# A change to a kernel

A Trainium2 kernel in raw Bass. Each change is traced through the code before it is run; then its result is given, and at the end why.

## The inputs

From the reference program:

~~~python
kernel_name = 'mk_conv_attn_hybrid_d2_conv_nchw384_68fdc5'
~~~

The reference program's inputs, by name, type and shape:

~~~text
x: float32 [4, 384, 32, 32]
L0_conv_x_proj_weight: float32 [4, 44, 384]
L0_conv_dt_projs_weight: float32 [4, 384, 12]
L0_conv_dt_projs_bias: float32 [4, 384]
L0_conv_A_logs: float32 [1536, 16]
L0_conv_Ds: float32 [1536]
L0_conv_ln_weight: float32 [384]
L0_conv_ln_bias: float32 [384]
L1_attn_Wq: float32 [384, 384]
L1_attn_Wk: float32 [384, 384]
L1_attn_Wv: float32 [384, 384]
L1_ffn_gate_w: float32 [384, 4]
L1_ffn_gate_b: float32 [4]
L1_ffn_w1: float32 [4, 384, 1536]
L1_ffn_b1: float32 [4, 1536]
L1_ffn_w2: float32 [4, 1536, 384]
L1_ffn_b2: float32 [4, 384]
~~~

## The kernel

This version passes the check below. Parts that the changes do not touch are left out, as marked.

~~~python
from contextlib import ExitStack
import concourse.bass as bass
from concourse import mybir
F32 = mybir.dt.float32
BF16 = mybir.dt.bfloat16
ALU = mybir.AluOpType
ACT = mybir.ActivationFunctionType
AX = mybir.AxisListType
P = 128
NB, C, HH, WW = 4, 384, 32, 32
L = HH * WW
CT = C // P
HALF = 512
NH = L // HALF
K, N, R = 4, 16, 12
BC = 2 * N
TT = L // P
NE, HID = 4, 4 * C
PAIRS = HID // (2 * P)
GROUP = C // 32
EPS = 1e-5
MASKED = -1e30
RING = 3
SCALE = float(C) ** -0.5
DTB, ALOG, DSK, LNW, LNB, CHAN = 0, K, K + K * N, 2 * K + K * N, 2 * K + K * N + 1, 2 * K + K * N + 2
def build(nc, x, xpw, dtw, chan, wqkv, gate_w, gate_b, b1, b2, wpk, gmat, lower, out):
    with ExitStack() as ctx:
        def sb(name, shape, dt=F32):
            return ctx.enter_context(nc.sbuf_tensor(name, shape, dt))
        def sem(name):
            return ctx.enter_context(nc.semaphore(name))
# ... lines 32 to 40 left out
        acc = sb("acc", [P, CT, L])
# ... lines 42 to 54 left out
        ident = sb("ident", [P, P])
# ... lines 56 to 77 left out
        ps = ctx.enter_context(nc.psum_tensor("ps", [P, 8 * HALF], F32))
        def banks(a, n=1):
            return ps[:, a * HALF:(a + n) * HALF]
        PB, PM, PH, PY = 0, 2, 3, 5
        PO = 7
        BLOCKS = [(j, o) for j in range(CT) for o in range(CT) if abs(j - o) <= 1]
# ... lines 84 to 102 left out
        x_full = sem("x_loaded")
        xres_full = sem("residual_loaded")
        gn_step = sem("gn_step")
        gm_full = sem("group_blocks_loaded")
        gn_rstd = sem("gn_rstd")
        u_ready = sem("u_normed")
        acc_init = sem("acc_started")
        misc_full = sem("misc_full")
        misc_free = sem("misc_free")
        split_step = sem("split_step")
        sp_exp = sem("softplus_exp")
        sp_ln = sem("softplus_log")
        sp_corr = sem("softplus_corrected")
        sp_one = sem("softplus_rounded")
        dt_full = sem("dt_full")
        dt_read = sem("dt_read")
        dt_abs = sem("dt_abs")
        dt_dve = sem("dt_step_vector")
        dt_pool = sem("dt_step_gpsimd")
        dtu_dve = sem("dtu_vector")
        dtu_pool = sem("dtu_gpsimd")
        b_full = sem("b_row_full")
        dbu_done = sem("dbu_done")
        da_done = sem("da_done")
        scan_done = sem("scan_done")
        hc_done = sem("hc_done")
        acc_done = sem("acc_done")
        ln_mean = sem("ln_mean")
        ln_cent = sem("ln_centred")
        ln_sq = sem("ln_squared")
        ln_var = sem("ln_var")
        ln_log = sem("ln_log")
        ln_rstd = sem("ln_rstd")
        ln_out = sem("ln_out")
        ssm_act = sem("ssm_activated")
        x1_ssm = sem("x1_from_scan")
        wq_full = sem("wqkv_loaded")
        kv_full = sem("kv_full")
        kv_copy = sem("kv_copied")
        q_full = sem("q_full")
        q_copy = sem("q_copied")
        s_full = sem("scores_full")
        sm_step = sem("softmax_step")
        p_exp = sem("probs_exp")
        p_norm = sem("probs_normed")
        pt_full = sem("probs_turned")
        pt_copy = sem("probs_copied")
        o_full = sem("attn_out_full")
        x1_attn = sem("x1_from_attention")
        g_full = sem("gate_scores_full")
        g_step = sem("gate_step")
        g_exp = sem("gate_exp")
        g_norm = sem("gate_normed")
        g_turn = sem("gate_turned")
        g_copy = sem("gate_copied")
        b2_load = sem("second_biases_loaded")
        b2_full = sem("b2_full")
        b2_add = sem("b2_added")
        w_full = [sem(f"weights_loaded_{i}") for i in range(RING)]
        pair_used = sem("pair_used")
        l1_full = sem("hidden_full")
        gelu_done = sem("gelu_done")
        sel_copy = sem("expert_row_selected")
        gbc_full = sem("gate_row_full")
        gbc_copy = sem("gate_row_copied")
        y_read = sem("expert_out_read")
        x1_ffn = sem("x1_from_experts")
        out_done = sem("out_stored")
        CONST_LOADS = 6
        GN_STEPS, SPLIT_STEPS, GATE_STEPS = 12, 6, 14
        MISC_K = NH + 2 * N
        AHEAD = N - 6
        GN_K = 1
        T_NORM, T_KV, T_TILE, T_GATE = 3, 5, 7, 16
        SIDE = T_GATE + 5
        KV = TT + CT * NH
        E_B = NE * NH
        PAIRS_B = E_B * PAIRS
        block = ctx.enter_context(nc.Block())
        def is_int(i, value):
            return isinstance(i, int) and i == value
        def first_of_all(b, k):
            return is_int(b, 0) and k == 0
        def following(b, k):
            if k + 1 < K:
                return b, k + 1
            return None if is_int(b, NB - 1) else (b + 1, 0)
        def c_use(b, k, n):
            late = n - (AHEAD + 1) if isinstance(n, int) else 0
            halves = min(max(late, 0), NH) if following(b, k) else 0
            sums = 0 if is_int(b, NB - 1) else 2 if k > GN_K else max(late - NH, 0) if k == GN_K else 0
            return b * (K * MISC_K + 2) + n * 2 + (2 + k * MISC_K + NH + halves + sums)
        def rows_use(b, k, s):
            if first_of_all(b, k):
                return 2 + s
            return (c_use(b, k - 1, AHEAD + 1 + s) if k else c_use(b - 1, K - 1, AHEAD + 1 + s)) + 2
        def sums_use(b, stat):
            return stat if is_int(b, 0) else c_use(b - 1, GN_K, AHEAD + 3 + stat) + 2
        def pairs_at(m):
            def before(m):
                return min(m - SIDE + (m // 8 - SIDE // 8), PAIRS_B)
            assert before(K * N - 1) < before(K * N) == PAIRS_B
            return range(before(m), before(m + 1))
        def rev(ap, k):
            return ap[:, ::-1] if k >= 2 else ap
        def by_rows(ap, k):
            return ap.rearrange("p (w h) -> p h w", w=WW) if k % 2 else ap.rearrange("p (h w) -> p h w", w=WW)
        def rows(ap):
            return ap.rearrange("p (h w) -> p h w", w=WW)
        @block.sync
        def _(sp):
# ... lines 214 to 222 left out
            def image(b):
                return x[bass.ds(b, 1)].rearrange("b (t p) l -> p (b t) l", p=P)
            def experts(b, e0, e1):
                with sp.Fori(e0, e1) as e:
                    for chunk in range(NH):
                        for p in range(PAIRS):
                            sp.wait_ge(pair_used, (b * NE + e) * (NH * PAIRS) + (chunk * PAIRS + p + 1))
                            sp.dma_start(ring[:, p % RING, :],
                                         wpk[bass.ds(e * PAIRS + p, 1)].rearrange("g p n -> p (g n)")
                                         ).then_inc(w_full[p % RING], 16)
            def attention_weights(b):
                sp.wait_ge(pair_used, b * PAIRS_B + RING)
                sp.dma_start(wq_sb, wqkv.rearrange("(t p) m n -> p t m n", p=P)).then_inc(wq_full, 16)
            def residual(b):
                sp.dma_start(spare[:], image(b)).then_inc(xres_full, 16)
            def store(b):
                sp.wait_ge(x1_ffn, b * E_B + (E_B + 1))
                sp.dma_start(out[bass.ds(b, 1)].rearrange("b (t p) l -> p (b t) l", p=P), x1[:]).then_inc(out_done, 16)
            def beside(b):
                attention_weights(b - 1)
                sp.wait_ge(q_full, (b - 1) * TT + TT)
                sp.dma_start(b2_sb, b2).then_inc(b2_load, 16)
                sp.wait_ge(g_copy, b)
                if is_int(b, NB - 1):
                    residual(b)
                else:
                    group_blocks()
                    sp.dma_start(spare[:], image(b + 1)).then_inc(x_full, 16)
                experts(b - 1, 0, NE)
                if not is_int(b, NB - 1):
                    sp.wait_ge(u_ready, (b + 1) * CT + CT)
                    residual(b)
                store(b - 1)
            def group_blocks():
                sp.dma_start(gm_w, gmat.rearrange("g p n -> p g n")).then_inc(gm_full, 16)
# ... lines 258 to 275 left out
        def _(pool):
# ... lines 277 to 290 left out
            def image(b):
                for k in range(K):
# ... lines 293 to 295 left out
                    pool.wait_ge(sp_corr, kk * CT + 2)
                    pool.tensor_tensor(step, step, dbu[:, 1, :], ALU.add).then_inc(dt_pool, 1)
                    pool.wait_ge(dt_pool, kk * 2 + 1)
                    pool.tensor_tensor(d, d, step, ALU.add).then_inc(dt_pool, 1)
                    pool.wait_ge(dt_pool, kk * 2 + 2)
                    pool.tensor_tensor(step, d, u[:, 1, :], ALU.mult).then_inc(dtu_pool, 1)
                    def products(n, par):
                        for j in range(CT):
                            if j == 0:
                                pool.wait_ge(misc_free, c_use(b, k, n) + 3)
                            pool.wait_ge(scan_done, (kk * N + n) * CT + (CT + j + 1))
                            pool.tensor_tensor(h[:, j, :], h[:, j, :], cbc[:, par, :], ALU.mult).then_inc(hc_done, 1)
                    with pool.Fori(0, AHEAD, 2) as n:
                        products(n, 0)
# ... lines 310 to 316 left out
        def _(act):
# ... lines 318 to 321 left out
            def norm_squares(c, src, sq):
                for j in range(CT):
                    act.wait_ge(ln_cent, c * CT + (j + 1))
                    act.activation(sq[:, j, :], src[:, j, :], ACT.Square).then_inc(ln_sq, 1)
            def norm_rstd(c, r):
                act.wait_ge(ln_var, c + 1)
                act.activation(r, banks(PH, 2), ACT.Ln, bias=eps_c[:, 0:1]).then_inc(ln_log, 1)
                act.wait_ge(ln_log, c + 1)
                act.activation(r, r, ACT.Exp, scale=-0.5).then_inc(ln_rstd, 1)
            def group_mean(b):
                act.wait_ge(misc_full, sums_use(b, 0) + 1)
                act.activation(gmean[:], banks(PM)[:, 0:CT], ACT.Copy).then_inc(misc_free, 1)
            def group_rstd(b):
                act.wait_ge(misc_full, sums_use(b, 1) + 1)
                act.activation(gvar[:], banks(PM)[:, 0:CT], ACT.Ln, bias=eps_c[:, 0:1]).then_inc(misc_free, 1)
                act.wait_ge(misc_free, sums_use(b, 1) + 2)
                act.activation(grstd[:], gvar[:], ACT.Exp, scale=-0.5).then_inc(gn_rstd, 1)
            def copy_rows(b, k, s):
                if s == 0:
                    act.wait_ge(split_step, (b * K + k) * SPLIT_STEPS + 1)
                act.wait_ge(misc_full, rows_use(b, k, s) + 1)
                act.activation(xd[0:3 * BC + R, s * HALF:(s + 1) * HALF], banks(PM)[0:3 * BC + R, :],
                               ACT.Copy).then_inc(misc_free, 1)
            def step_tile(b, k, j):
                kk = b * K + k
                if not first_of_all(b, k):
                    act.wait_ge(da_done, kk * (N * CT) + (j + 1 - CT))
                act.wait_ge(dt_full, kk * CT + (j + 1))
                act.activation(dt[:, j, :], banks(PB, 2), ACT.Identity,
                               bias=ch[:, j, DTB + k:DTB + k + 1]).then_inc(dt_read, 1)
            def step_exp(b, k, j):
                kk = b * K + k
                act.wait_ge(dt_read, kk * CT + (j + 1))
                act.activation(tmp[:, j, :], dt[:, j, :], ACT.Abs).then_inc(dt_abs, 1)
                act.wait_ge(dt_abs, kk * CT + (j + 1))
                act.activation(tmp[:, j, :], tmp[:, j, :], ACT.Exp, scale=-1.0).then_inc(sp_exp, 1)
            def steps(b, k):
                kk = b * K + k
                step_exp(b, k, 0)
                for j in range(1, CT):
                    step_tile(b, k, j)
                    step_exp(b, k, j)
                c_row(b, k, 0, 0)
                act.wait_ge(dbu_done, kk * (N * CT) + 1)
                for j in range(CT):
                    act.wait_ge(sp_exp, kk * CT + (j + 1))
                    act.activation(dtu[:, j, :], tmp[:, j, :], ACT.Ln, bias=one_c[:, 0:1]).then_inc(sp_ln, 1)
                act.wait_ge(sp_corr, kk * CT + CT)
# ... lines 370 to 379 left out
            def c_half(b, k, n, par, s):
                if s == 0 and not (first_of_all(b, k) and isinstance(n, int) and n == 0):
                    act.wait_ge(hc_done, ((b * K + k) * N + n - 1) * CT + 1)
                act.wait_ge(misc_full, c_use(b, k, n) + (s + 1))
                act.activation(by_rows(cbc[:, par, :], k)[:, s * (HH // NH):(s + 1) * (HH // NH), :],
                               rows(banks(PM)), ACT.Copy).then_inc(misc_free, 1)
            def decays(b, k, n):
                after = following(b, k) if isinstance(n, int) else None
# ... lines 388 to 400 left out
            def state(b, k, n, par):
                decays(b, k, n)
                if not is_int(n, N - 1):
                    c_row(b, k, n + 1, 1 - par)
            def c_row(b, k, n, par):
                for s in range(NH):
                    c_half(b, k, n, par, s)
            def scan_gelu(b):
                for j in range(CT):
                    act.wait_ge(ln_out, b * (3 * CT) + (j + 1))
                    act.activation(x1[:, j, :], x1[:, j, :], ACT.Gelu, scale=ch[:, j, LNW:LNW + 1],
                                   bias=ch[:, j, LNB:LNB + 1]).then_inc(ssm_act, 1)
            def kv_copies(b, i0, i1):
                for i in range(i0, i1):
                    act.wait_ge(kv_full, b * KV + (i + 1))
                    src = banks(PH + i % 2)
                    if i < TT:
                        act.activation(vv[:, i, :], src[:, 0:C], ACT.Copy).then_inc(kv_copy, 1)
                    else:
                        o, s = (i - TT) // NH, (i - TT) % NH
                        act.activation(kt[:, o, s * HALF:(s + 1) * HALF], src, ACT.Copy).then_inc(kv_copy, 1)
            def q_tile(b, i):
                act.wait_ge(q_full, b * TT + (i + 1))
                act.activation(qt[:], banks(PH)[:, 0:C].rearrange("p (t n) -> p t n", t=CT), ACT.Copy).then_inc(q_copy, 1)
            def probs(b, i):
                w = (i + 1) * P
                act.wait_ge(sm_step, b * (3 * TT) + 3 * (i + 1))
                if i >= 2:
                    act.wait_ge(pt_full, b * TT + (i - 1))
                act.activation(prob[i % 2][:, 0:w], banks(PY, 2)[:, 0:w], ACT.Exp, scale=SCALE,
                               bias=nbias[:, i % 2:i % 2 + 1], accum_out=rsum[:, i % 2:i % 2 + 1]).then_inc(p_exp, 1)
            def turned(b, i):
                w = (i + 1) * P
                act.wait_ge(pt_full, b * TT + (i + 1))
                if i >= 1:
                    act.wait_ge(o_full, b * TT + i)
                act.activation(pt[:, 0:w], banks(PH, 2)[:, 0:w], ACT.Copy).then_inc(pt_copy, 1)
            def gate_exp(b):
                act.wait_ge(g_step, b * GATE_STEPS + 3)
                act.activation(gp, gs, ACT.Exp).then_inc(g_exp, 1)
            def gate_rows(b):
                act.wait_ge(g_turn, b + 1)
                act.activation(gt, banks(PY, 2)[0:NE, :], ACT.Copy).then_inc(g_copy, 1)
            def gate_row(b, q):
                if q % PAIRS != 1:
                    return
                ec = q // PAIRS
                act.wait_ge(gbc_full, b * E_B + (ec + 1))
                act.activation(gbc[:], banks(PY), ACT.Copy).then_inc(gbc_copy, 1)
# ... lines 450 to 459 left out
            def side(b, m):
                if m == 0:
                    norm_squares(b * 3, x1, tmp)
                if m == 1:
                    norm_rstd(b * 3, t1)
                if m == 2:
                    scan_gelu(b)
                if m == T_NORM:
                    norm_squares(b * 3 + 1, xln, tmp)
                if m == T_NORM + 1:
                    norm_rstd(b * 3 + 1, rstd)
                if m == T_KV:
                    kv_copies(b, 0, TT)
                if m == T_KV + 1:
                    kv_copies(b, TT, KV)
                i = m - T_TILE
                if 1 <= i <= TT:
                    turned(b, i - 1)
                if 0 <= i < TT:
                    probs(b, i)
                if 0 <= i + 1 < TT:
                    q_tile(b, i + 1)
                if m == T_GATE:
                    norm_squares(b * 3 + 2, xln, spare)
                if m == T_GATE + 1:
                    norm_rstd(b * 3 + 2, rstd)
                if m == T_GATE + 2:
                    gate_exp(b)
                if m == T_GATE + 3:
                    gate_rows(b)
            def beside(b):
                for k in range(K):
                    for n in range(N):
                        m = k * N + n
                        if m < SIDE:
                            state(b, k, n, n % 2)
                            side(b - 1, m)
                            continue
                        decays(b, k, n)
                        for i, q in enumerate(pairs_at(m)):
                            activate(b - 1, q)
                            if i == 0 and n < N - 1:
                                c_row(b, k, n + 1, 1 - n % 2)
                            gate_row(b - 1, q)
            group_mean(0)
            group_rstd(0)
            copy_rows(0, 0, 0)
            copy_rows(0, 0, 1)
            step_tile(0, 0, 0)
            steps(0, 0)
            for k in range(K):
                state(0, k, 0, 0)
                state(0, k, 1, 1)
                with act.Fori(2, AHEAD, 2) as n:
                    state(0, k, n, 0)
                    state(0, k, n + 1, 1)
                for n in range(AHEAD, N):
                    state(0, k, n, n % 2)
            with act.Fori(1, NB - 1) as b:
                beside(b)
            beside(NB - 1)
            for m in range(SIDE):
                side(NB - 1, m)
            for q in range(PAIRS_B):
                activate(NB - 1, q)
                gate_row(NB - 1, q)
        @block.vector
        def _(dve):
            for s in (x1_ssm, split_step, dtu_dve, misc_free, hc_done, gelu_done, dbu_done, y_read, x1_ffn, out_done):
                dve.sem_inc(s, 1)
            dve.sem_inc(scan_done, CT)
            dve.sem_inc(acc_done, CT)
            dve.sem_inc(pair_used, RING)
            dve.wait_ge(c_exp, 1)
            dve.tensor_scalar(nega, nega, -1.0, None, ALU.mult).then_inc(c_dve, 1)
            dve.tensor_reduce(dsum[:], ch[:, :, DSK:DSK + K], AX.X, ALU.add).then_inc(c_dve, 1)
            dve.wait_ge(c_dve, 2)
            def norm_centre(c, src, dst, bank):
                dve.wait_ge(ln_mean, c + 1)
                for j in range(CT):
                    dve.tensor_tensor(dst[:, j, :], src[:, j, :], banks(bank, 2), ALU.subtract).then_inc(ln_cent, 1)
            def norm_scale(c, dst, r):
                dve.wait_ge(ln_rstd, c + 1)
                for j in range(CT):
                    dve.tensor_tensor(dst[:, j, :], dst[:, j, :], r, ALU.mult).then_inc(ln_out, 1)
            def channel_stats(b, src):
                g0 = b * GN_STEPS
                dve.wait_ge(x_full, b * 16 + 16)
                for j in range(CT):
                    for s in range(NH):
                        dve.bn_stats(bn[:, j, s, :], src[:, j, s * HALF:(s + 1) * HALF]).then_inc(gn_step, 1)
                dve.wait_ge(gn_step, g0 + 6)
                dve.memset(gvar[:], 0.0)
                for j in range(CT):
                    dve.bn_aggr(mv[:, j, :], bn[:, j, :, :]).then_inc(gn_step, 1)
            def spread(b):
                g0 = b * GN_STEPS
                dve.wait_ge(misc_free, sums_use(b, 0) + 2)
                dve.tensor_tensor(gvar[:], mv[:, :, 0], gmean[:], ALU.subtract).then_inc(gn_step, 1)
                dve.wait_ge(gn_step, g0 + 10)
                dve.tensor_tensor(gvar[:], gvar[:], gvar[:], ALU.mult).then_inc(gn_step, 1)
                dve.wait_ge(gn_step, g0 + 11)
                dve.tensor_tensor(mv[:, :, 1], mv[:, :, 1], gvar[:], ALU.add).then_inc(gn_step, 1)
            def norm_image(b, src):
                dve.wait_ge(gn_rstd, b + 1)
                for j in range(CT):
                    dve.tensor_scalar(u[:, j, :], src[:, j, :], gmean[:, j:j + 1], grstd[:, j:j + 1],
                                      ALU.subtract, ALU.mult).then_inc(u_ready, 1)
            def start_sum(b):
                for j in range(CT):
                    dve.wait_ge(u_ready, b * CT + (j + 1))
                    dve.tensor_scalar(acc[:, j, :], u[:, j, :], dsum[:, j:j + 1], None, ALU.mult).then_inc(acc_init, 1)
            def split_rows(b, k):
                s0 = (b * K + k) * SPLIT_STEPS
                S, rows3 = bcs[:, k % 2, :], 3 * BC
                rest = dbu[:, 0, :]
                done = 0 if first_of_all(b, k) else N - AHEAD - 4
                dve.wait_ge(scan_done, (b * K + k) * (N * CT) + (1 - done) * CT)
                dve.wait_ge(misc_free, rows_use(b, k, NH - 1) + 2)
# ... lines 579 to 589 left out
            def correction(b, k, j):
                kk = b * K + k
                dve.wait_ge(scan_done, kk * (N * CT) + CT)
                dve.wait_ge(sp_exp, kk * CT + (j + 1))
                dve.tensor_scalar(dt[:, j, :], dt[:, j, :], 0.0, None, ALU.max)
                dve.tensor_scalar(dbu[:, j, :], tmp[:, j, :], 1.0, -1.0, ALU.add, ALU.add).then_inc(sp_one, 1)
                dve.wait_ge(sp_one, kk * CT + (j + 1))
                dve.tensor_tensor(dbu[:, j, :], tmp[:, j, :], dbu[:, j, :], ALU.subtract).then_inc(sp_corr, 1)
            def steps(b, k):
                kk = b * K + k
                for i, j in enumerate((0, 2)):
                    d, step = dt[:, j, :], dtu[:, j, :]
                    dve.wait_ge(sp_ln, kk * CT + (j + 1))
                    dve.wait_ge(sp_corr, kk * CT + (j + 1))
                    dve.tensor_tensor(step, step, dbu[:, j, :], ALU.add).then_inc(dt_dve, 1)
                    dve.wait_ge(dt_dve, kk * 4 + (2 * i + 1))
                    dve.tensor_tensor(d, d, step, ALU.add).then_inc(dt_dve, 1)
                    dve.wait_ge(dt_dve, kk * 4 + (2 * i + 2))
                    dve.tensor_tensor(step, d, u[:, j, :], ALU.mult).then_inc(dtu_dve, 1)
            def inputs(b, k, n, first=False):
                g = (b * K + k) * N + n
                for j in range(CT):
                    if first:
                        if j == 1:
                            dve.wait_ge(dtu_pool, (b * K + k) + 1)
                        else:
                            dve.wait_ge(dtu_dve, (b * K + k) * 2 + (j // 2 + 2))
                    if j == 0:
                        dve.wait_ge(b_full, g + 1)
                    dve.wait_ge(scan_done, g * CT + (j + 1))
                    dve.tensor_tensor(by_rows(dbu[:, j, :], k), rows(dtu[:, j, :]), rows(banks(PB, 2)),
                                      ALU.mult).then_inc(dbu_done, 1)
            def scans(b, k, n):
                g = (b * K + k) * N + n
                for j in range(CT):
                    dve.wait_ge(da_done, g * CT + (j + 1))
                    dve.wait_ge(dbu_done, g * CT + (j + 2))
                    dve.wait_ge(acc_done, g * CT + (j + 1))
                    dve.tensor_tensor_scan(rev(h[:, j, :], k), rev(da[:, j, :], k), rev(dbu[:, j, :], k),
                                           0.0, ALU.mult, ALU.add).then_inc(scan_done, 1)
            def sums(b, k, n):
                g = (b * K + k) * N + n
                for j in range(CT):
                    if k == 0 and is_int(n, 0):
                        dve.wait_ge(acc_init, b * CT + (j + 1))
                    dve.wait_ge(hc_done, g * CT + (j + 2))
                    dve.tensor_tensor(rows(acc[:, j, :]), rows(acc[:, j, :]), by_rows(h[:, j, :], k),
                                      ALU.add).then_inc(acc_done, 1)
            def slot(b, k, n, side):
                after = following(b, k)
                more = not is_int(b, NB - 1)
                scans(b, k, n)
                side(0)
                if after and n == AHEAD and k == K - 1:
                    dve.wait_ge(dtu_pool, b * K + K)
                    dve.wait_ge(dtu_dve, b * (2 * K) + (2 * K + 1))
                    norm_image(b + 1, spare)
                if after and n == AHEAD + 3:
                    split_rows(*after)
                if n + 1 < N:
                    inputs(b, k, n + 1)
                side(1)
                if after and n == N - 1:
                    correction(*after, 0)
                    correction(*after, 1)
                sums(b, k, n)
                if more and k == GN_K and n == AHEAD + 1:
                    channel_stats(b + 1, spare)
                if more and k == GN_K and n == AHEAD + 3:
                    spread(b + 1)
                if after and n == N - 1:
                    correction(*after, 2)
                    steps(*after)
                side(2)
            def scan_residual(b):
                dve.wait_ge(xres_full, b * 16 + 16)
                for j in range(CT):
                    dve.wait_ge(ssm_act, b * CT + (j + 1))
                    dve.tensor_tensor(x1[:, j, :], x1[:, j, :], spare[:, j, :], ALU.add).then_inc(x1_ssm, 1)
            def maximum(b, i):
                w, s0, r = (i + 1) * P, b * (3 * TT), i % 2
                sc = banks(PY, 2)
                dve.wait_ge(s_full, b * TT + (i + 1))
                dve.tensor_tensor(sc[:, i * P:w], sc[:, i * P:w], tri[:], ALU.add).then_inc(sm_step, 1)
                dve.wait_ge(sm_step, s0 + (3 * i + 1))
                dve.tensor_reduce(rmax[:, r:r + 1], sc[:, 0:w], AX.X, ALU.max).then_inc(sm_step, 1)
                dve.wait_ge(sm_step, s0 + (3 * i + 2))
                dve.tensor_scalar(nbias[:, r:r + 1], rmax[:, r:r + 1], -SCALE, None, ALU.mult).then_inc(sm_step, 1)
            def weights(b, i):
                w, r = (i + 1) * P, i % 2
                dve.wait_ge(p_exp, b * TT + (i + 1))
                dve.reciprocal(rinv[:, r:r + 1], rsum[:, r:r + 1]).then_inc(p_norm, 1)
                dve.wait_ge(p_norm, b * (2 * TT) + (2 * i + 1))
                dve.tensor_scalar(prob[r][:, 0:w], prob[r][:, 0:w], rinv[:, r:r + 1], None, ALU.mult).then_inc(p_norm, 1)
            def attended(b, i):
                dve.wait_ge(o_full, b * TT + (i + 1))
                t = x1[:, :, i * P:(i + 1) * P]
                dve.tensor_tensor(t, t, banks(PO)[:, 0:C].rearrange("p (t n) -> p t n", t=CT),
                                  ALU.add).then_inc(x1_attn, 1)
            def each(ap):
                return ap.unsqueeze(2).broadcast_to([P, TT, NE])
            def gate(b):
                g0 = b * GATE_STEPS
                count = [0]
                def step(ins):
                    count[0] += 1
                    ins.then_inc(g_step, 1)
                    dve.wait_ge(g_step, g0 + count[0])
                dve.wait_ge(g_full, b + 1)
                step(dve.tensor_tensor(gs, banks(PO)[:, 0:TT * NE].rearrange("p (t e) -> p t e", e=NE),
                                       gb_sb[:].unsqueeze(1).broadcast_to([P, TT, NE]), ALU.add))
                step(dve.tensor_reduce(gr, gs, AX.X, ALU.max))
                step(dve.tensor_tensor(gs, gs, each(gr), ALU.subtract))
                dve.wait_ge(g_exp, b + 1)
                step(dve.tensor_reduce(gr, gp, AX.X, ALU.add))
                step(dve.reciprocal(gi, gr))
                step(dve.tensor_tensor(gp, gp, each(gi), ALU.mult))
# ... lines 707 to 720 left out
            def second_biases(b):
                for i in range(CT * NH):
                    dve.wait_ge(b2_full, b * (CT * NH) + (i + 1))
                    t = x1[:, i // NH, (i % NH) * HALF:(i % NH + 1) * HALF]
                    dve.tensor_tensor(t, t, banks(PH + i % 5), ALU.add).then_inc(b2_add, 1)
            def expert_out(b, ec):
                g = b * E_B + ec
# ... lines 728 to 730 left out
                dve.tensor_tensor(ytmp[:], banks(PY, CT).rearrange("p (t n) -> p t n", t=CT),
                                  gbc[:].unsqueeze(1).broadcast_to([P, CT, HALF]), ALU.mult).then_inc(y_read, 1)
                dve.wait_ge(y_read, g + 2)
                chunk = ec % NH
                t = x1[:, :, chunk * HALF:(chunk + 1) * HALF]
                dve.tensor_tensor(t, t, ytmp[:], ALU.add).then_inc(x1_ffn, 1)
            def side(b, m, part, scan=True):
                i = m - T_TILE
                if part == 1:
                    if 0 <= i < TT:
                        maximum(b, i)
                    if m == 0:
                        dve.wait_ge(out_done, b * 16 + 1)
                        norm_centre(b * 3, acc, x1, PY)
                        if scan:
                            dve.wait_ge(ln_cent, b * (3 * CT) + CT)
                            start_sum(b + 1)
                    if m == T_NORM:
                        norm_centre(b * 3 + 1, x1, xln, PY)
                    if m == T_GATE:
                        norm_centre(b * 3 + 2, x1, xln, PY)
                if part == 2:
                    if m == 1:
                        norm_scale(b * 3, x1, t1)
                    if m == 2:
                        scan_residual(b)
                    if m == T_NORM + 1:
                        norm_scale(b * 3 + 1, xln, rstd)
                    if 0 <= i < TT:
                        weights(b, i)
                    if 1 <= i <= TT:
                        attended(b, i - 1)
                    if m == T_GATE + 1:
                        norm_scale(b * 3 + 2, xln, rstd)
                    if m == T_GATE + 2:
                        gate(b)
                    if m == T_GATE + 4:
                        second_biases(b)
            def experts(b, m):
                for q in pairs_at(m):
                    if q > PAIRS and q % PAIRS == 1:
                        expert_out(b, q // PAIRS - 1)
            def beside(b):
                for k in range(K):
                    for n in range(N):
                        m = k * N + n
                        if m < SIDE:
                            slot(b, k, n, lambda part: side(b - 1, m, part))
                        else:
                            slot(b, k, n, lambda part: experts(b - 1, m) if part == 0 else None)
                        if after_last(b, k, n):
                            continue
                        if n == N - 1:
                            inputs(*following(b, k), 0, True)
                expert_out(b - 1, E_B - 1)
            def after_last(b, k, n):
                return n == N - 1 and following(b, k) is None
            channel_stats(0, u)
            spread(0)
            norm_image(0, u)
            start_sum(0)
            split_rows(0, 0)
            for j in range(CT):
                correction(0, 0, j)
            steps(0, 0)
            inputs(0, 0, 0, True)
            for k in range(K):
                with dve.Fori(0, AHEAD) as n:
                    scans(0, k, n)
                    inputs(0, k, n + 1)
                    sums(0, k, n)
                for n in range(AHEAD, N):
                    slot(0, k, n, lambda part: None)
                inputs(*following(0, k), 0, True)
            with dve.Fori(1, NB - 1) as b:
                beside(b)
            beside(NB - 1)
            for m in range(SIDE):
                for part in range(3):
                    side(NB - 1, m, part, False)
            for ec in range(E_B):
                expert_out(NB - 1, ec)
        @block.tensor
        def _(pe):
            pe.wait_ge(c_load, 16 * CONST_LOADS)
            pe.wait_ge(c_pool, 6)
            def over_channels(bank, src):
                for s in range(NH):
                    for j in range(CT):
                        mm = pe.matmul(banks(bank + s), mean_w[:], src[:, j, s * HALF:(s + 1) * HALF],
                                       start=(j == 0), stop=(j == CT - 1))
                return mm
            def norm_mean(bank, src):
                over_channels(bank, src).then_inc(ln_mean, 1)
            def norm_var(c, sq):
                pe.wait_ge(ln_sq, c * CT + CT)
                over_channels(PH, sq).then_inc(ln_var, 1)
            def group_sums(b, stat):
                if stat == 0:
# ... lines 830 to 832 left out
                for o in range(CT):
                    near = [j for j in range(CT) if (j, o) in BLOCKS]
                    for j in near:
                        mm = pe.matmul(banks(PM)[:, o:o + 1], gm_w[:, BLOCKS.index((j, o)), :],
                                       mv[:, j, stat:stat + 1], start=(j == near[0]), stop=(j == near[-1]))
                mm.then_inc(misc_full, 1)
            def make_rows(b, k, s):
                if k == 0:
                    pe.wait_ge(u_ready, b * CT + CT)
                pe.wait_ge(misc_free, rows_use(b, k, s) + 1)
                for j in range(CT):
                    mm = pe.matmul(banks(PM)[0:3 * BC + R, :], xpw_sb[:, j, k, :],
                                   u[:, j, s * HALF:(s + 1) * HALF], start=(j == 0), stop=(j == CT - 1))
                mm.then_inc(misc_full, 1)
            def step_tile(b, k, j):
                kk = b * K + k
                if j == 0:
                    pe.wait_ge(misc_free, rows_use(b, k, NH - 1) + 2)
                    pe.wait_ge(dbu_done, kk * (N * CT) + 1)
                else:
                    pe.wait_ge(dt_read, kk * CT + j)
                for s in range(NH):
                    mm = pe.matmul(banks(PB + s), dtw_sb[:, k, j * P:(j + 1) * P],
                                   xd[3 * BC:3 * BC + R, s * HALF:(s + 1) * HALF], start=True, stop=True)
                mm.then_inc(dt_full, 1)
            def b_row(b, k, n):
                kk = b * K + k
                S = bcs[0:3 * BC, k % 2, :]
                pe.wait_ge(split_step, kk * SPLIT_STEPS + (SPLIT_STEPS + 1))
                if isinstance(n, int) and n == 0:
                    pe.wait_ge(dt_read, kk * CT + CT)
                else:
                    pe.wait_ge(dbu_done, (kk * N + n) * CT + 1)
                for s in range(NH):
                    mm = pe.matmul(banks(PB + s), sel[0:3 * BC, bass.ds(n, 1), :].rearrange("p a n -> p (a n)"),
                                   S[:, s * HALF:(s + 1) * HALF], start=True, stop=True)
                mm.then_inc(b_full, 1)
            def c_half(b, k, n, s):
                pe.wait_ge(misc_free, c_use(b, k, n) + (s + 1))
                pe.matmul(banks(PM), sel[0:3 * BC, bass.ds(n + N, 1), :].rearrange("p a n -> p (a n)"),
                          bcs[0:3 * BC, k % 2, s * HALF:(s + 1) * HALF], start=True, stop=True).then_inc(misc_full, 1)
            def state_rows(b, k, n):
                b_row(b, k, n)
                c_half(b, k, n, 0)
                c_half(b, k, n, 1)
            def next_direction(b, k, n):
                after = following(b, k)
                if after and n - AHEAD in range(NH):
                    make_rows(*after, n - AHEAD)
                if k == GN_K and not is_int(b, NB - 1):
                    if n == AHEAD + 2:
                        group_sums(b + 1, 0)
                    if n == AHEAD + 3:
                        group_sums(b + 1, 1)
                if after and n == N - 2:
                    step_tile(*after, 0)
            def before_slot(b, k, n):
                if n < N - 1:
                    b_row(b, k, n + 1)
                elif following(b, k):
                    step_tile(*following(b, k), 1)
            def between(b, k, n):
                if n < N - 1:
                    c_half(b, k, n + 1, 0)
                    c_half(b, k, n + 1, 1)
                elif following(b, k):
                    step_tile(*following(b, k), 2)
                    state_rows(*following(b, k), 0)
            def kv_groups(b, i0, i1):
                for i in range(i0, i1):
                    if i >= 2:
                        pe.wait_ge(kv_copy, b * KV + (i - 1))
                    for c in range(CT):
                        if i < TT:
                            mm = pe.matmul(banks(PH + i % 2)[:, 0:C], xln[:, c, i * P:(i + 1) * P],
                                           wq_sb[:, c, 2, :], start=(c == 0), stop=(c == CT - 1))
                        else:
                            o, s = (i - TT) // NH, (i - TT) % NH
                            mm = pe.matmul(banks(PH + i % 2), wq_sb[:, c, 1, o * P:(o + 1) * P],
                                           xln[:, c, s * HALF:(s + 1) * HALF], start=(c == 0), stop=(c == CT - 1))
                    mm.then_inc(kv_full, 1)
            def q_tile(b, i):
                if i == 0:
# ... lines 916 to 918 left out
                for o in range(CT):
                    for c in range(CT):
                        mm = pe.matmul(banks(PH)[:, o * P:(o + 1) * P], wq_sb[:, c, 0, o * P:(o + 1) * P],
                                       xln[:, c, i * P:(i + 1) * P], start=(c == 0), stop=(c == CT - 1))
                mm.then_inc(q_full, 1)
            def scores(b, i):
                w = (i + 1) * P
                if i == 0:
                    pe.wait_ge(kv_copy, b * KV + KV)
                else:
                    pe.wait_ge(p_exp, b * TT + i)
                pe.wait_ge(q_copy, b * TT + (i + 1))
                for a in range(0, w, HALF):
                    z = min(w, a + HALF)
                    for c in range(CT):
                        mm = pe.matmul(banks(PY, 2)[:, a:z], qt[:, c, :], kt[:, c, a:z],
                                       start=(c == 0), stop=(c == CT - 1))
                mm.then_inc(s_full, 1)
            def turn(b, i):
                pe.wait_ge(p_norm, b * (2 * TT) + (2 * i + 2))
                if i + 1 < TT:
                    pe.wait_ge(q_copy, b * TT + (i + 2))
                for s in range(i + 1):
                    mm = pe.transpose(banks(PH, 2)[:, s * P:(s + 1) * P], prob[i % 2][:, s * P:(s + 1) * P], ident[:])
                mm.then_inc(pt_full, 1)
            def attend(b, i):
                if i >= 1:
                    pe.wait_ge(x1_attn, b * TT + i)
                pe.wait_ge(pt_copy, b * TT + (i + 1))
                for o in range(CT):
                    for s in range(i + 1):
                        mm = pe.matmul(banks(PO)[:, o * P:(o + 1) * P], vv[:, s, o * P:(o + 1) * P],
                                       pt[:, s * P:(s + 1) * P], start=(s == 0), stop=(s == i))
                mm.then_inc(o_full, 1)
            def gate_scores(b):
                pe.wait_ge(ln_out, b * (3 * CT) + 3 * CT)
                for t in range(TT):
                    for c in range(CT):
                        mm = pe.matmul(banks(PO)[:, t * NE:(t + 1) * NE], xln[:, c, t * P:(t + 1) * P], gw_sb[:, c, :],
                                       start=(c == 0), stop=(c == CT - 1))
                mm.then_inc(g_full, 1)
            def gate_turn(b):
                pe.wait_ge(g_norm, b * 2 + 2)
                for t in range(TT):
                    mm = pe.transpose(banks(PY, 2)[0:NE, t * P:(t + 1) * P], gp[:, t, :], ident[:])
                mm.then_inc(g_turn, 1)
            def second_biases(b):
                pe.wait_ge(g_copy, b + 1)
                pe.wait_ge(b2_load, b * 16 + 16)
                for i in range(CT * NH):
                    if i == 5:
                        pe.wait_ge(b2_add, b * (CT * NH) + 1)
                    pe.matmul(banks(PH + i % 5), b2_sb[:, i // NH * P:(i // NH + 1) * P],
                              gt[:, (i % NH) * HALF:(i % NH + 1) * HALF], start=True, stop=True).then_inc(b2_full, 1)
            def side(b, m):
                if m == 0:
                    pe.wait_ge(acc_done, b * (K * N * CT) + (K * N * CT + CT))
                    pe.wait_ge(y_read, b * E_B + 1)
                    norm_mean(PY, acc)
                if m == 1:
                    norm_var(b * 3, tmp)
                if m == T_NORM:
                    pe.wait_ge(x1_ssm, b * CT + (CT + 1))
                    norm_mean(PY, x1)
                if m == T_NORM + 1:
                    norm_var(b * 3 + 1, tmp)
                if m == T_KV:
                    pe.wait_ge(wq_full, b * 16 + 16)
                    pe.wait_ge(ln_out, b * (3 * CT) + 2 * CT)
                    kv_groups(b, 0, TT)
                if m == T_KV + 1:
                    kv_groups(b, TT, KV)
                i = m - T_TILE
                if 0 <= i < TT:
                    scores(b, i)
                if 1 <= i <= TT:
                    turn(b, i - 1)
                    attend(b, i - 1)
                if 0 <= i + 1 < TT:
                    q_tile(b, i + 1)
                if m == T_GATE:
                    pe.wait_ge(x1_attn, b * TT + TT)
                    norm_mean(PY, x1)
                if m == T_GATE + 1:
                    norm_var(b * 3 + 2, spare)
                if m == T_GATE + 2:
                    gate_scores(b)
                if m == T_GATE + 3:
                    gate_turn(b)
                if m == T_GATE + 4:
                    second_biases(b)
            def expert_step(b, e, chunk, p, lag, between=lambda: None):
                ec = (b * NE + e) * NH + chunk
                cols = slice(chunk * HALF, (chunk + 1) * HALF)
                w1 = ring[:, p % RING, 0:CT * 2 * P].rearrange("p (t n) -> p t n", t=CT)
                pe.wait_ge(w_full[p % RING], ec * (16 * PAIRS // RING) + 16 * (p // RING + 1))
                pe.wait_ge(gelu_done, ec * (2 * PAIRS) + (2 * p + 1))
                for s in range(2):
                    for c in range(CT):
                        mm = pe.matmul(banks(PH + s), w1[:, c, s * P:(s + 1) * P], xln[:, c, cols],
                                       start=(c == 0), stop=(c == CT - 1))
                    mm.then_inc(l1_full, 1)
                between()
                if p == 1:
                    pe.wait_ge(y_read, ec + 1)
                    if chunk == 0:
                        pe.wait_ge(sel_copy, b * NE + (e + 1))
                    pe.matmul(banks(PY), selc, gt[:, cols], start=True, stop=True).then_inc(gbc_full, 1)
                if p == 0:
                    if lag:
                        expert_second(ec - 1, PAIRS - 1)
                else:
                    expert_second(ec, p - 1)
            def expert_second(ec, p):
# ... lines 1033 to 1036 left out
                for o in range(CT):
                    for s in range(2):
                        mm = pe.matmul(banks(PY + o), w2[:, s, o * P:(o + 1) * P], hid[:, p % 2, s, :],
                                       start=(p == 0 and s == 0), stop=(p == PAIRS - 1 and s == 1))
                mm.then_inc(pair_used, 1)
            def beside(b):
                for k in range(K):
                    for n in range(N):
                        m = k * N + n
                        before_slot(b, k, n)
                        if m < SIDE:
                            between(b, k, n)
                            if n < N - 2:
                                next_direction(b, k, n)
                            side(b - 1, m)
                            if n == N - 2:
                                next_direction(b, k, n)
                            continue
                        for i, q in enumerate(pairs_at(m)):
                            if q == 0:
                                pe.wait_ge(b2_add, (b - 1) * (CT * NH) + CT * NH)
                            expert_step(b - 1, q // (NH * PAIRS), q // PAIRS % NH, q % PAIRS, q > 0,
                                        (lambda: between(b, k, n)) if i == 0 else lambda: None)
                        next_direction(b, k, n)
                expert_second((b - 1) * E_B + (E_B - 1), PAIRS - 1)
            group_sums(0, 0)
            group_sums(0, 1)
            make_rows(0, 0, 0)
            make_rows(0, 0, 1)
            step_tile(0, 0, 0)
            step_tile(0, 0, 1)
            step_tile(0, 0, 2)
            state_rows(0, 0, 0)
            for k in range(K):
                with pe.Fori(0, AHEAD) as n:
                    state_rows(0, k, n + 1)
                for n in range(AHEAD, N):
                    before_slot(0, k, n)
                    between(0, k, n)
                    next_direction(0, k, n)
            with pe.Fori(1, NB - 1) as b:
                beside(b)
            beside(NB - 1)
            for m in range(SIDE):
                side(NB - 1, m)
            pe.wait_ge(b2_add, NB * CT * NH)
            for e in range(NE):
                for chunk in range(NH):
                    for p in range(PAIRS):
                        expert_step(NB - 1, e, chunk, p, e + chunk + p > 0)
            expert_second(NB * E_B - 1, PAIRS - 1)
_INS = ["x", "xpw", "dtw", "chan", "wqkv", "gate_w", "gate_b", "b1", "b2", "wpk", "gmat", "lower"]
def kernel(**inputs):
    import numpy as np
    import concourse.bacc as bacc
    from concourse.bass_utils import run_bass_kernel_spmd
    a = {k: np.ascontiguousarray(v) for k, v in inputs.items()}
    proj = a["L0_conv_x_proj_weight"].transpose(2, 0, 1)
    rows = proj[:, :, R:]
    per_channel = [a["L0_conv_dt_projs_bias"].T,
                   a["L0_conv_A_logs"].reshape(K, C, N).transpose(1, 0, 2).reshape(C, K * N),
                   a["L0_conv_Ds"].reshape(K, C).T, a["L0_conv_ln_weight"][:, None], a["L0_conv_ln_bias"][:, None]]
    w1 = a["L1_ffn_w1"].reshape(NE, CT, P, PAIRS, 2 * P).transpose(0, 3, 2, 1, 4).reshape(NE * PAIRS, P, CT * 2 * P)
    w2 = a["L1_ffn_w2"].reshape(NE, PAIRS, 2, P, C).transpose(0, 1, 3, 2, 4).reshape(NE * PAIRS, P, 2 * C)
    groups = np.arange(C) // GROUP
    gmat = (groups[:, None] == groups[None]).astype(np.float32) / np.float32(GROUP)
    data = {
        "x": a["x"].reshape(NB, C, L),
        "xpw": np.concatenate([rows, rows, rows, proj[:, :, :R]], axis=2),
        "dtw": a["L0_conv_dt_projs_weight"].transpose(2, 0, 1),
        "chan": np.concatenate(per_channel, axis=1),
# ... lines 1108 to 1116 left out
    }
    nc = bacc.Bacc("TRN2", target_bir_lowering=False, num_devices=1)
    arrays, aps = {}, []
    for name in _INS:
        arr = np.ascontiguousarray(data[name])
        arrays[f"in_{name}"] = arr
        aps.append(nc.dram_tensor(f"in_{name}", arr.shape, mybir.dt.from_np(arr.dtype), kind="ExternalInput").ap())
    out = nc.dram_tensor("out_0", (NB, C, L), F32, kind="ExternalOutput").ap()
    build(nc, *aps, out)
    r = run_bass_kernel_spmd(nc, [arrays], core_ids=[0])
    return r.results[0]["out_0"].reshape(NB, C, HH, WW)
~~~

## The check

Each version is built for the chip and then run in the instruction-level simulator with its race detector on. The run must end, and the outputs must be finite and agree with the reference within bounds. A version can fail by a data race, a semaphore race, a deadlock, NaN or inf, wrong values, a read of memory that it has not written, or a refusal by the build. The simulator fills memory that was never written with NaN and refuses most reads of bytes that still belong to an earlier tile.

## Change 1, to the kernel above

~~~diff
--- before.py
+++ after.py
@@ -127,6 +127,7 @@
         scan_done = sem("scan_done")
         hc_done = sem("hc_done")
         acc_done = sem("acc_done")
+        acc_pe = sem("acc_tensor")
         ln_mean = sem("ln_mean")
         ln_cent = sem("ln_centred")
         ln_sq = sem("ln_squared")
@@ -171,6 +172,7 @@
         CONST_LOADS = 6
         GN_STEPS, SPLIT_STEPS, GATE_STEPS = 12, 6, 14
         MISC_K = NH + 2 * N
+        SUM_PE = 2
         AHEAD = N - 6
         GN_K = 1
         T_NORM, T_KV, T_TILE, T_GATE = 3, 5, 7, 16
@@ -529,6 +531,7 @@
                 dve.sem_inc(s, 1)
             dve.sem_inc(scan_done, CT)
             dve.sem_inc(acc_done, CT)
+            dve.sem_inc(acc_pe, SUM_PE)
             dve.sem_inc(pair_used, RING)
             dve.wait_ge(c_exp, 1)
             dve.tensor_scalar(nega, nega, -1.0, None, ALU.mult).then_inc(c_dve, 1)
@@ -619,15 +622,33 @@
                     dve.wait_ge(scan_done, g * CT + (j + 1))
                     dve.tensor_tensor(by_rows(dbu[:, j, :], k), rows(dtu[:, j, :]), rows(banks(PB, 2)),
                                       ALU.mult).then_inc(dbu_done, 1)
-            def scans(b, k, n):
+            def scans(b, k, n, lag=False):
                 g = (b * K + k) * N + n
                 for j in range(CT):
+                    if j == SUM_PE and lag:
+                        last_sum(k, n - 1)
+                    if is_int(b, 0) and j < SUM_PE:
+                        dve.wait_ge(acc_pe, g * SUM_PE + (j + 1))
                     dve.wait_ge(da_done, g * CT + (j + 1))
                     dve.wait_ge(dbu_done, g * CT + (j + 2))
                     dve.wait_ge(acc_done, g * CT + (j + 1))
                     dve.tensor_tensor_scan(rev(h[:, j, :], k), rev(da[:, j, :], k), rev(dbu[:, j, :], k),
                                            0.0, ALU.mult, ALU.add).then_inc(scan_done, 1)
+            def last_sum(k, n):
+                j, g = SUM_PE, k * N + n
+                if is_int(g, 0):
+                    dve.wait_ge(acc_init, CT)
+                dve.wait_ge(hc_done, g * CT + (j + 2))
+                dve.tensor_tensor(rows(acc[:, j, :]), rows(acc[:, j, :]), by_rows(h[:, j, :], k),
+                                  ALU.add).then_inc(acc_done, CT)
             def sums(b, k, n):
+                if is_int(b, 0):
+                    if n == N - 1:
+                        if k == K - 1:
+                            dve.wait_ge(acc_pe, K * N * SUM_PE + SUM_PE)
+                            dve.tensor_copy(acc[:, 0:SUM_PE, :], banks(PH, SUM_PE * NH).rearrange("p (t l) -> p t l", l=L))
+                        last_sum(k, n)
+                    return
                 g = (b * K + k) * N + n
                 for j in range(CT):
                     if k == 0 and is_int(n, 0):
@@ -638,7 +659,7 @@
             def slot(b, k, n, side):
                 after = following(b, k)
                 more = not is_int(b, NB - 1)
-                scans(b, k, n)
+                scans(b, k, n, is_int(b, 0))
                 side(0)
                 if after and n == AHEAD and k == K - 1:
                     dve.wait_ge(dtu_pool, b * K + K)
@@ -795,10 +816,11 @@
             steps(0, 0)
             inputs(0, 0, 0, True)
             for k in range(K):
-                with dve.Fori(0, AHEAD) as n:
-                    scans(0, k, n)
+                scans(0, k, 0)
+                inputs(0, k, 1)
+                with dve.Fori(1, AHEAD) as n:
+                    scans(0, k, n, True)
                     inputs(0, k, n + 1)
-                    sums(0, k, n)
                 for n in range(AHEAD, N):
                     slot(0, k, n, lambda part: None)
                 inputs(*following(0, k), 0, True)
@@ -875,6 +897,21 @@
                 b_row(b, k, n)
                 c_half(b, k, n, 0)
                 c_half(b, k, n, 1)
+            def start_sum():
+                pe.wait_ge(acc_init, SUM_PE)
+                for j in range(SUM_PE):
+                    for s in range(NH):
+                        pe.matmul(banks(PH + j * NH + s), ident[:], acc[:, j, s * HALF:(s + 1) * HALF],
+                                  start=True, stop=False)
+            def sum_state(k, n):
+                g, last = k * N + n, k == K - 1 and is_int(n, N - 1)
+                for j in range(SUM_PE):
+                    pe.wait_ge(hc_done, g * CT + (j + 2))
+                    for s in range(NH):
+                        mm = pe.matmul(banks(PH + j * NH + s), ident[:],
+                                       by_rows(h[:, j, :], k)[:, s * (HH // NH):(s + 1) * (HH // NH), :],
+                                       start=False, stop=last)
+                    mm.then_inc(acc_pe, 1)
             def next_direction(b, k, n):
                 after = following(b, k)
                 if after and n - AHEAD in range(NH):
@@ -1067,12 +1104,15 @@
             step_tile(0, 0, 1)
             step_tile(0, 0, 2)
             state_rows(0, 0, 0)
+            start_sum()
             for k in range(K):
                 with pe.Fori(0, AHEAD) as n:
                     state_rows(0, k, n + 1)
+                    sum_state(k, n)
                 for n in range(AHEAD, N):
                     before_slot(0, k, n)
                     between(0, k, n)
+                    sum_state(k, n)
                     next_direction(0, k, n)
             with pe.Fori(1, NB - 1) as b:
                 beside(b)
~~~

### Trace

1. The hunks in order.
- A new semaphore `acc_pe`.
- The constant `SUM_PE = 2`.
- The vector block adds `SUM_PE` to `acc_pe` at its start, beside the existing `dve.sem_inc(acc_done, CT)`.
- `scans` gains `lag`. At `j == SUM_PE` it calls `last_sum(k, n - 1)`, and in image 0 tiles 0 and 1 wait on `acc_pe`. The new `last_sum` adds h tile 2 into acc tile 2 and increments `acc_done` by CT. `sums` for image 0 now does nothing except at n = 15, where the last direction also copies PSUM banks 3 to 6 into acc tiles 0 and 1.
- `slot` passes `is_int(b, 0)` as `lag`.
- The vector image 0 loop peels n = 0, starts its Fori at 1 and drops `sums`.
- The tensor block gains `start_sum` and `sum_state`, matmuls with `ident` into banks PH to PH + 3.
- `start_sum` is called once before the tensor image 0 loops, and the loops call `sum_state`.

2. PSUM banks. `PB, PM, PH, PY = 0, 2, 3, 5` and `PO = 7`. The running sums use `banks(PH + j * NH + s)`, that is banks 3, 4, 5, 6. Image 0's state rows use banks 0 and 1, and the C rows and group sums use bank 2. The attention and expert work in banks 3 to 7 belongs to `side(b - 1, ...)` and `experts(b - 1, ...)`, which begin only with image 1. Its first write is `norm_mean(PY, acc)`, behind `acc_done >= 192 + 3 = 195`. There is no overlap in image 0.

3. Accumulation bits. `start_sum` gives each of the four banks one matmul with `start=True` over all 512 columns and 128 partitions. The later ones use `start=False`. The Trainium skill's PSUM page says a matmul with the first flag clears the bits of its bank and quadrants, and the following ones add where the bits are set. Each group has its own bank and no other group opens there, so the sums would accumulate.

4. Legality of operands. The moving operand is SBUF fp32, 16 rows of 32 = 512 elements, with partitions from dim 0 only. The output is one bank of 512 fp32. For odd k, `by_rows` gives a stepped view of h with 3 dims. The output is written as `[P, 512]` while the moving view is `[P, 16, 32]`. The element counts agree, and no printed line requires equal ranks. The `tensor_copy` reads PSUM and writes SBUF on the vector engine, and its views are both `[P, 2, 1024]`. No refusal is shown.

5. First tensor steps. `start_sum` waits `acc_init >= 2`, which the vector `start_sum(0)` provides for tiles 0 and 1. `ident` precedes it through `pe.wait_ge(c_pool, 6)` as for the other constants. In the first Fori trip `state_rows(0, 0, 1)` waits `dbu_done >= 4`. That semaphore starts at 1 and gains 3 from `inputs(0, 0, 0, True)`, giving 4. Then `sum_state(0, 0)` waits `hc_done >= 2` and `>= 3`, from 1 plus the pool's products of tiles 0 and 1. These come from scans of state 0, so no cycle appears there.

6. `acc_pe` counts. It starts at 2, and each state adds 2. Scan of state g, tile j waits `g * 2 + (j + 1)`.
- g = 0 waits 1 and 2, met by the initial 2.
- g = 1 waits 3 and 4, met by `sum_state` of state 0.
- The end wait is `4 * 16 * 2 + 2 = 130`, which equals 2 + 128.
The count is right.

7. `acc_done` counts. Question: does the existing wait in `scans` still fit an increment that now happens in the middle of the next state's scans? The quoted wait, kept for every j, is `dve.wait_ge(acc_done, g * CT + (j + 1))`. The printed increments are the initial CT, `sums` with 1 per tile (now skipped in image 0) and `last_sum` with CT.
- g = 0: `scans(0, 0, 0)` has `lag` False. The semaphore is 3, the waits are 1, 2, 3, and all three scans go. `inputs(0, 0, 1)` follows, needing `scan_done >= 4, 5, 6`, met by 3 + 3.
- g = 1: this is the first trip of `with dve.Fori(1, AHEAD) as n`, calling `scans(0, k, n, True)`. At j = 0 the condition `j == SUM_PE and lag` is false, so no `last_sum` is issued. The `acc_pe` wait of 3 can be met. Then `acc_done` must reach 1 * 3 + 1 = 4. It holds 3.
The increment that would raise it to 6 is in `last_sum(0, 0)`, placed at j = 2 of this same call, behind this wait on the same vector stream.

8. Could something else supply it? Among the printed lines `acc_done` is incremented only in the vector block. The tensor block only waits on it, in `side`. Its total in that wait, `K * N * CT + CT` for one image, equals the initial 3 plus 3 for each of 64 states, so there is no room for an unseen producer. The left-out parts of `decays`, `split_rows` and the pool block therefore have no part in this count.

9. A general trip confirms it. Before j = 0 of state g with lag, `last_sum` has run for states up to g - 2, giving 3 + 3(g - 1) = 3g, against a wait of 3g + 1. Tile 1 wants 3g + 2. The wait is one state ahead of the lagged sum for tiles 0 and 1. Tile 2 alone would be fine, as 3g + 3 is reached just before it. The loop can never pass its first trip, on any schedule.

10. What else stops. Scan of state 1 tile 0 never issues, so `scan_done` stays at 6. The pool product of state 1 tile 0 waits for `(0 + 1) * 3 + (3 + 0 + 1) = 7` and stays blocked. The tensor engine finishes `sum_state(0, 0)`, then in `b_row(0, 0, 2)` waits `dbu_done >= 7`, which 1 + 6 from the two `inputs` calls can meet. It halts in the next sum, where `hc_done >= 5` never comes, unless an earlier wait already holds it.

11. Remaining places. In `last_sum`, `is_int(g, 0)` is false when n comes from the Fori register, even on the trip where n - 1 is 0. The `acc_init >= CT` wait is therefore never emitted for state 0. Tile 2 of acc is written by the vector `start_sum(0)` and read by that sum with no explicit wait of its own, while the tensor wait covers only 2 increments. The VectorE page warns that queue order is not a same-engine read-after-write guarantee. Whether another left-out vector wait covers it cannot be told, and the instruction sits behind the blocked wait of step 7, so it is never reached.

12. Races before the stop. The tensor read of h tile 0 of state 0 follows the pool's product by `hc_done`, and the overwriting scan of state 1 is guarded by `acc_pe >= 3`. The tensor read of acc follows `acc_init`. Banks 3 to 6 have no other user yet. Nothing printed fails earlier.

13. Weighing. The self-wait on `acc_done` at state 1, tile 0 is certain and is met first. The missing `acc_init` wait is only possible and lies behind it. A refusal over the rank of the matmul views is a small residual risk. The forecast is that the vector stream stops at `acc_done >= 4` with the value at 3, and the other engines stall after it.

Verdict before the run: it deadlocks (chance of passing: 2 in 100).

### Result

The version deadlocked.

~~~text
DeadlockException: Deadlock detected!
simulate(): machine quiescent with 15 timeline(s) still parked — deadlock:
  Core 0: DVE waits for an instruction of its own.
  The program has branches, so an instruction said to be still to come may never run.
  Core 0: DVE is stuck at I-7550 (TensorScalarPtr, kernel.py:635): acc_done (Sem132) is 3 and must be >= 4. DVE I-7567 (TensorTensor, kernel.py:642) would add 3, but comes 8 instructions after this wait, on the same engine; 415 more instructions would add to it.
  Core 0: ACT is stuck at I-1715 (EventSemaphore, just before kernel.py:380): scan_done (Sem130) is 6 and must be >= 7. DVE I-7550 (TensorScalarPtr, kernel.py:635) would add 1, but DVE is stuck at it; 476 more instructions would add to it.
  Core 0: PE is stuck at I-14155 (Matmult, kernel.py:911): hc_done (Sem131) is 4 and must be >= 5. PL I-495 (TensorTensor, kernel.py:309) adds 1 on each pass of its loop, and PL is stuck in that loop at I-520; 191 more instructions would add to it.
  Core 0: SP is stuck at I-64 (DMACopy, kernel.py:259): dtu_vector (Sem125) is 3 and must be >= 5. DVE I-7765 (TensorTensor, kernel.py:611) would add 1
~~~

## Trying a fix

Step 7 found this fault: DVE I-7550 is state 1's tile 0 scan, waiting acc_done >= 4 at 3, ahead of last_sum's I-7567. The other engines' waits follow from it; the SP line is cut. Step 11's acc_init condition is also mended.

~~~diff
--- before.py
+++ after.py
@@ -630,12 +630,13 @@
                     if is_int(b, 0) and j < SUM_PE:
                         dve.wait_ge(acc_pe, g * SUM_PE + (j + 1))
+                    else:
+                        dve.wait_ge(acc_done, g * CT + (j + 1))
                     dve.wait_ge(da_done, g * CT + (j + 1))
                     dve.wait_ge(dbu_done, g * CT + (j + 2))
-                    dve.wait_ge(acc_done, g * CT + (j + 1))
                     dve.tensor_tensor_scan(rev(h[:, j, :], k), rev(da[:, j, :], k), rev(dbu[:, j, :], k),
                                            0.0, ALU.mult, ALU.add).then_inc(scan_done, 1)
             def last_sum(k, n):
                 j, g = SUM_PE, k * N + n
-                if is_int(g, 0):
+                if k == 0:
                     dve.wait_ge(acc_init, CT)
                 dve.wait_ge(hc_done, g * CT + (j + 2))
~~~

In image 0, acc_pe guards h tiles 0 and 1 after the tensor reads, while tile 2 waits for 3g + 3, which last_sum has just supplied. Image 1 finds acc_done at 195 and needs 193 first. The acc_init wait of 3 is met before the loop. The remaining risk is a cycle through left-out decays or pool lines, or a numerical or race fault that the deadlock hid; both look small. Chance of passing: 86 in 100.

The patched version passed the check.

The run confirms the `else:` as the cure in build and simulator; the patched version was not run on a chip. It gives up no part of the change. The `acc_init` hunk was not tested alone and is not shown to be needed: before the change `is_int(n, 0)` was equally false inside the vector Fori, and that kernel passed. `if k == 0:` now repeats this wait for all 16 states of direction 0. The check asked for no other mend.

## Why change 1 failed

The rule comes from the code and the message: a wait cannot be met by a later instruction of its own stream. Before the change, `sums` issued all three increments of a state ahead of the next state's `scans`, so every tile's wait could be met. A chip would hang too (not run); the Trainium skill's page on hangs lists unsatisfiable semaphore waits as a cause.

The trace in hindsight. The forecast was right. Step 7 decided it, and step 9 generalised it correctly. Step 10's pool wait for 7 with `scan_done` at 6 is the count at which the message shows ACT, an engine that step 10 does not name; its PE-side stop recounts to the message's `hc_done` 4 of 5.

The patched version's pass settles, for the build and simulator, step 13's doubt over the rank of the matmul views. Step 11 left cover by unseen vector waits open, but a printed one does it: `correction(0, 0, j)` waits on its own `sp_one` increment, issued after `start_sum(0)` on the vector engine's in-order queue. Nothing about the chip follows from that pass.

To carry over. When an in-order stream's increments are batched or delayed into the next iteration, recount every remaining wait on that semaphore at the first delayed trip, tile by tile. Check that tiles whose reader moved to another engine are ordered after that reader, here by its new semaphore, and that any wait they keep on the old semaphore asks only for a count that can be reached before it.
